# A change to a kernel

A Trainium2 kernel in Tile for eight cores. Each change is traced through the code before it is run; then its result is given, and at the end why.

## The inputs

From the reference program:

~~~python
kernel_name = 'mk_cond_seq_d2_seqx_r2_972a48'
~~~

The reference program's inputs, by name, type and shape, before any split over the cores:

~~~text
x: bfloat16 [8, 512, 512]
cond_256: bfloat16 [8, 128]
L0_cond_attn_gamma_w: bfloat16 [512, 128]
L0_cond_attn_beta_w: bfloat16 [512, 128]
L0_cond_W_q: bfloat16 [512, 512]
L0_cond_W_k: bfloat16 [512, 512]
L0_cond_W_v: bfloat16 [512, 512]
L0_cond_W_o: bfloat16 [512, 512]
L0_cond_attn_alpha_w: bfloat16 [512, 128]
L0_cond_ffn_gamma_w: bfloat16 [512, 128]
L0_cond_ffn_beta_w: bfloat16 [512, 128]
L0_cond_gate_w: bfloat16 [2048, 512]
L0_cond_hidden_w: bfloat16 [2048, 512]
L0_cond_out_w: bfloat16 [512, 2048]
L0_cond_out_b: bfloat16 [512]
L0_cond_ffn_alpha_w: bfloat16 [512, 128]
L1_cond_norm_w: bfloat16 [512, 128]
L1_cond_up_w: bfloat16 [4096, 512]
L1_cond_down_w: bfloat16 [512, 2048]
~~~

## The kernel

This version passes the check below. Lines that stand in the diff are not repeated here, as marked.

~~~python
from concourse import mybir
import concourse.bass as bass
from concourse.masks import make_identity
AF = mybir.ActivationFunctionType
ALU = mybir.AluOpType
AX = mybir.AxisListType
ET = mybir.EngineType
BF = mybir.dt.bfloat16
F16 = mybir.dt.float16
F32 = mybir.dt.float32
def input_shard_spec():
    return {
        "x": (("core_a", "core_b", "hbm"), None, None),
        "cond_256": (("core_a", "core_b", "hbm"), None),
    }
def kernel(tc, ins, outs):
    nc = tc.nc
    P = 128
    SC = float((16 / 512) ** 0.5)
    x = ins["x"]
    cond = ins["cond_256"]
    out = outs[0]
    from contextlib import ExitStack
    with ExitStack() as es:
# ... lines 25 to 44 stand in the diff
        load_mod("L0_cond_attn_beta_w")
        def wtile(key, rows):
            return wp.tile([P, 4, rows], BF, name="w_" + key)
        wA = wp.tile([P, 4, 4, 512], BF, tag="wA", name="wA")
        WqT, WkT, WvT, WoT = (wA[:, i] for i in range(4))
        gT = wtile("gate", 2048)
        hT_w = wtile("hid", 2048)
        upT = wtile("up", 4096)
        outT = wp.tile([P, 16, 512], BF, name="w_out")
        dnT = wp.tile([P, 16, 512], BF, name="w_dn")
# ... lines 55 to 62 stand in the diff
            return f
        def thunk_cols(dst, key, c0, n):
# ... lines 65 to 99 stand in the diff
                nc.vector.tensor_scalar(out=cv[:, 16:20], in0=pc[:, 0:4], scalar1=1.0, scalar2=None, op0=ALU.add)
            else:
# ... lines 102 to 302 stand in the diff
            for t in range(4):
                cc.remote_dma_broadcast_einops(every[t], mine[:, t, :], remote_sem=sems[t], repeat="R p f -> S p R f")
            for t in range(4):
                cc.wait_inc(sems[t], 16, acquire=[every[t]])
        for t in range(4):
            nc.sync.dma_start(out=out[:, t * 128:(t + 1) * 128, :].rearrange("r p d -> p r d"), in_=every[t])
~~~

## The check

Each version is built for the chip and then run in the instruction-level simulator with its race detector on. The run must end, and the outputs must be finite and agree with the reference within bounds. A version can fail by a data race, a semaphore race, a deadlock, NaN or inf, wrong values, a read of memory that it has not written, or a refusal by the build. The simulator fills memory that was never written with NaN and refuses most reads of bytes that still belong to an earlier tile. Tile gives a tile its slot at its first write; tiles of one tag take their slots in the order in which the code first writes them, while other ready work may be reordered; a deadlock over slots is found when the kernel is built. The race detector takes semaphore waits and drains, with what follows from them, as order. Queue order serves between TensorE's matmuls and transposes, except in the row-tile case below; on another engine it does not order a compute instruction's write after an earlier compute instruction's read, whatever the distance. It also counts as data races, when nothing orders them, two engines on one PSUM bank and 32-partition quadrant, reads included; two matmuls from different row tiles of one tiling mode into one bank and quadrant; and two Pool instructions in which different Q7 cores both read or both write the same 16 partitions, the cores being counted from each operand's start partition. A wait on an engine's compute instruction covers its earlier compute instructions. Most reads of SBUF or PSUM bytes last written under another tensor's name are refused, padding included.

## Change 1, to the kernel above

~~~diff
--- before.py
+++ after.py
@@ -25,20 +25,20 @@
         wp = es.enter_context(tc.sbuf_pool(name="wp", bufs=1))
         sp = es.enter_context(tc.sbuf_pool(name="sp", bufs=1))
         rp = es.enter_context(tc.sbuf_pool(name="rp", bufs=2))
-        pp = es.enter_context(tc.sbuf_pool(name="pp", bufs=3))
-        ps_s = es.enter_context(tc.psum_pool(name="ps_s", bufs=3))
+        pp = es.enter_context(tc.sbuf_pool(name="pp", bufs=4))
+        ps_s = es.enter_context(tc.psum_pool(name="ps_s", bufs=2))
         ps_o = es.enter_context(tc.psum_pool(name="ps_o", bufs=1))
         ps_t = es.enter_context(tc.psum_pool(name="ps_t", bufs=1))
-        ps_m = es.enter_context(tc.psum_pool(name="ps_m", bufs=3))
-        es.enter_context(tc.manual_schedule(engines={ET.SP}))
+        ps_m = es.enter_context(tc.psum_pool(name="ps_m", bufs=2))
+        es.enter_context(tc.manual_schedule())
         xs = sp.tile([P, 4, 512], BF, name="xs")
         tT = sp.tile([P, 1], BF, name="tT")
-        nc.scalar.dma_start(out=xs[:], in_=x[0].rearrange("(t p) d -> p t d", p=P))
         nc.scalar.dma_start(out=tT[:], in_=cond.rearrange("b c -> c b"))
+        nc.sync.dma_start(out=xs[:], in_=x[0].rearrange("(t p) d -> p t d", p=P))
         outb = sp.tile([P, 512], BF, name="outb")
         modw = {}
         def load_mod(key):
-            t = sp.tile([P, 512], BF, tag="modw", bufs=4, name="mw_" + key)
+            t = sp.tile([P, 512], BF, name="mw_" + key)
             nc.sync.dma_start_transpose(out=t[:].rearrange("p (a r) -> p a r", a=1), in_=ins[key][:, :])
             modw[key] = t
         load_mod("L0_cond_attn_gamma_w")
@@ -55,8 +55,6 @@
         nc.sync.dma_start_transpose(out=WqT, in_=ins["L0_cond_W_q"][:, :])
         nc.sync.dma_start_transpose(out=WkT, in_=ins["L0_cond_W_k"][:, :])
         nc.sync.dma_start_transpose(out=WvT, in_=ins["L0_cond_W_v"][:, :])
-        nc.sync.dma_start_transpose(out=WoT, in_=ins["L0_cond_W_o"][:, :])
-        load_mod("L0_cond_attn_alpha_w")
         def thunk_rows(dst, key, r0, n):
             def f():
                 nc.sync.dma_start_transpose(out=dst[:, :, r0:r0 + n], in_=ins[key][r0:r0 + n, :])
@@ -65,35 +63,44 @@
             def f():
                 nc.sync.dma_start_transpose(out=dst[:, c0:c0 + n, :], in_=ins[key][:, c0 * 128:(c0 + n) * 128])
             return f
-        queue = []
-        queue.append(lambda: [load_mod(k) for k in ("L0_cond_ffn_gamma_w", "L0_cond_ffn_beta_w", "L0_cond_ffn_alpha_w", "L1_cond_norm_w")])
+        def mods(*keys):
+            return lambda: [load_mod(k) for k in keys]
+        load = {}
+        def when(n, *fs):
+            load.setdefault(n, []).extend(fs)
+        G = lambda r, n: thunk_rows(gT, "L0_cond_gate_w", r, n)
+        H = lambda r, n: thunk_rows(hT_w, "L0_cond_hidden_w", r, n)
+        U = lambda r, n: thunk_rows(upT, "L1_cond_up_w", r, n)
+        when(-1, mods("L0_cond_attn_alpha_w"), lambda: nc.sync.dma_start_transpose(out=WoT, in_=ins["L0_cond_W_o"][:, :]), G(0, 512))
+        when(3, mods("L0_cond_ffn_gamma_w", "L0_cond_ffn_beta_w"))
+        when(5, H(0, 512))
+        when(9, G(512, 512))
+        when(13, H(512, 512))
+        when(17, G(1024, 512))
+        when(19, H(1024, 512))
+        when(21, G(1536, 512))
+        when(23, H(1536, 512))
+        when(31, mods("L0_cond_ffn_alpha_w", "L1_cond_norm_w"), thunk_cols(outT, "L0_cond_out_w", 0, 8), thunk_cols(outT, "L0_cond_out_w", 8, 8))
+        when(32, thunk_cols(dnT, "L1_cond_down_w", 0, 8), thunk_cols(dnT, "L1_cond_down_w", 8, 8))
         for i in range(4):
-            queue.append(thunk_rows(gT, "L0_cond_gate_w", i * 512, 512))
-            queue.append(thunk_rows(hT_w, "L0_cond_hidden_w", i * 512, 512))
-        for i in range(4):
-            queue.append(thunk_cols(outT, "L0_cond_out_w", i * 4, 4))
-        for i in range(8):
-            queue.append(thunk_rows(upT, "L1_cond_up_w", (i // 2) * 512 + (i % 2) * 2048, 512))
-        for i in range(4):
-            queue.append(thunk_cols(dnT, "L1_cond_down_w", i * 4, 4))
-        def pop(n):
-            for _ in range(n):
-                if queue:
-                    queue.pop(0)()
+            when(33, U(2048 + i * 512, 512), U(i * 512, 512))
+        mhalf = sp.tile([P, 4], F32, name="mhalf")
+        nc.gpsimd.memset(mhalf[:], -0.5)
         ident = sp.tile([P, P], F16, name="ident")
         make_identity(nc, ident[:])
-        mhalf = sp.tile([P, 4], F32, name="mhalf")
-        nc.gpsimd.memset(mhalf[:], -0.5)
         ones_f = sp.tile([P, P], F32, name="ones_f")
         nc.gpsimd.memset(ones_f[:], 1.0)
         m1536 = sp.tile([P, 1], F32, name="m1536")
         nc.gpsimd.memset(m1536[:], -1536.0)
         trep = sp.tile([P, P], BF, name="trep")
-        nc.vector.tensor_scalar(out=trep[:], in0=ones_f[:], scalar1=tT[:, 0:1], scalar2=None, op0=ALU.mult)
         nc.gpsimd.dma_start(out=outb[:], in_=ins["L0_cond_out_b"].rearrange("(a d) -> a d", a=1).broadcast_to([P, 512]))
+        def mm_tile(name):
+            return ps_m.tile([P, 512], F32, tag="mm", name=name)
+        def pair_tile(name):
+            return ps_s.tile([P, 2, 512], F32, tag="s", name=name)
         cv = sp.tile([P, 20], F32, name="cv")
         def modvec(i, key):
-            pc = ps_m.tile([P, 512], F32, tag="mm", name="pc")
+            pc = mm_tile("pc")
             for c in range(4):
                 nc.tensor.matmul(pc[:, c:c + 1], lhsT=modw[key][:, c * 128:(c + 1) * 128], rhs=tT[:, 0:1], start=True, stop=True)
             if i == 4:
@@ -102,201 +109,370 @@
                 nc.vector.tensor_copy(cv[:, 4 * i:4 * i + 4], pc[:, 0:4])
         def alphavec(key, name):
             a = sp.tile([P, 512], F32, name=name)
-            pc = ps_m.tile([P, 512], F32, tag="mm", name="pca")
+            pc = mm_tile("pca")
             nc.tensor.matmul(pc[:], lhsT=trep[:], rhs=modw[key][:], start=True, stop=True)
-            nc.scalar.copy(a[:], pc[:])
+            nc.vector.tensor_copy(a[:], pc[:])
             return a
-        def rstd_of(src, name):
+        h1T = sp.tile([P, 4, 512], F16, tag="hT", name="h1T")
+        xn0 = sp.tile([P, 4, 512], F16, tag="V", name="xn0")
+        ss0 = sp.tile([P, 8], F32, name="ss0")
+        for t in range(4):
             junk = rp.tile([P, 512], BF, tag="junk", name="junk")
-            ss = rp.tile([P, 2], F32, tag="ss", bufs=4, name="ss")
-            nc.scalar.activation(out=junk[:], in_=src, func=AF.Square, accum_out=ss[:, 0:1])
-            nc.gpsimd.tensor_scalar(out=ss[:, 1:2], in0=ss[:, 0:1], scalar1=1.0 / 512, scalar2=1e-6, op0=ALU.mult, op1=ALU.add)
-            rs = rp.tile([P, 1], F32, tag="rs", bufs=4, name="rs")
-            nc.gpsimd.tensor_tensor(out=rs[:], in0=ss[:, 1:2], in1=mhalf[:, 0:1], op=ALU.pow)
-            return rs
-        def norm_T(src_of, tiles, dst, col0, gcol, bcol):
-            n = len(tiles)
-            for i, t in enumerate(tiles):
-                rs = rstd_of(src_of(t), "n")
-                xn = rp.tile([P, 512], F16, tag="xn", name="xn")
-                nc.vector.tensor_scalar(out=xn[:], in0=src_of(t), scalar1=rs[:, 0:1], scalar2=None, op0=ALU.mult)
-                pt = ps_t.tile([P, 4, 128], F16, tag="pt", name="pt")
-                for c in range(4):
-                    nc.tensor.transpose(out=pt[:, c, :], in_=xn[:, c * 128:(c + 1) * 128], identity=ident[:])
-                for c in range(4):
-                    o = dst[:, c, col0 + i * 128:col0 + (i + 1) * 128]
-                    if bcol is None:
-                        nc.scalar.activation(out=o, in_=pt[:, c, :], func=AF.Copy, scale=cv[:, gcol + c:gcol + c + 1])
-                    else:
-                        nc.scalar.activation(out=o, in_=pt[:, c, :], func=AF.Identity, scale=cv[:, gcol + c:gcol + c + 1], bias=cv[:, bcol + c:bcol + c + 1])
+            if t % 2 == 0:
+                nc.scalar.activation(out=junk[:], in_=xs[:, t, :], func=AF.Square, accum_out=ss0[:, t:t + 1])
+            else:
+                nc.vector.tensor_tensor_reduce(out=junk[:], in0=xs[:, t, :], in1=xs[:, t, :], scale=1.0, scalar=0.0, op0=ALU.mult, op1=ALU.add, accum_out=ss0[:, t:t + 1])
+        nc.gpsimd.tensor_scalar(out=ss0[:, 4:8], in0=ss0[:, 0:4], scalar1=1.0 / 512, scalar2=1e-6, op0=ALU.mult, op1=ALU.add)
+        rs0 = sp.tile([P, 4], F32, name="rs0")
+        nc.gpsimd.tensor_tensor(out=rs0[:], in0=ss0[:, 4:8], in1=mhalf[:], op=ALU.pow)
+        nc.vector.tensor_scalar(out=trep[:], in0=ones_f[:], scalar1=tT[:, 0:1], scalar2=None, op0=ALU.mult)
         modvec(0, "L0_cond_attn_gamma_w")
         modvec(1, "L0_cond_attn_beta_w")
-        h1T = sp.tile([P, 4, 512], F16, tag="hT", name="h1T")
-        norm_T(lambda t: xs[:, t, :], range(4), h1T, 0, 0, 4)
+        for t in range(4):
+            if t == 3:
+                nc.scalar.activation(out=xn0[:, t, :], in_=xs[:, t, :], func=AF.Copy, scale=rs0[:, t:t + 1])
+            else:
+                nc.vector.tensor_scalar(out=xn0[:, t, :], in0=xs[:, t, :], scalar1=rs0[:, t:t + 1], scalar2=None, op0=ALU.mult)
+        for c2 in range(2):
+            ptp = pair_tile("pt0")
+            for c in (2 * c2, 2 * c2 + 1):
+                pt = ptp[:, c % 2, :].bitcast(F16)
+                for t in range(4):
+                    nc.tensor.transpose(out=pt[:, t * 128:(t + 1) * 128], in_=xn0[:, t, c * 128:(c + 1) * 128], identity=ident[:])
+                src = pt[:, 0:512]
+                if c % 2 == 0:
+                    nc.scalar.activation(out=h1T[:, c, :], in_=src, func=AF.Identity, scale=cv[:, c:c + 1], bias=cv[:, 4 + c:5 + c])
+                else:
+                    nc.vector.tensor_scalar(out=h1T[:, c, :], in0=src, scalar1=cv[:, c:c + 1], scalar2=cv[:, 4 + c:5 + c], op0=ALU.mult, op1=ALU.add)
+        for f in load[-1]:
+            f()
+        tab = {}
+        def at(n, kind, fn):
+            tab.setdefault((n, kind), []).append(fn)
         QT = sp.tile([P, 4, 512], F16, name="QT")
         KT = sp.tile([P, 4, 512], F16, name="KT")
         V = sp.tile([P, 4, 512], F16, tag="V", name="V")
-        def proj_q(g):
-            p = ps_m.tile([P, 512], F32, tag="mm", name="pq")
-            for c in range(4):
-                nc.tensor.matmul(p[:], lhsT=WqT[:, c, g * 128:(g + 1) * 128], rhs=h1T[:, c, :], start=c == 0, stop=c == 3)
-            nc.scalar.activation(out=QT[:, g, :], in_=p[:], func=AF.Copy, scale=SC)
-        def proj_k(g):
-            p = ps_m.tile([P, 512], F32, tag="mm", name="pk")
-            for c in range(4):
-                nc.tensor.matmul(p[:], lhsT=WkT[:, c, g * 128:(g + 1) * 128], rhs=h1T[:, c, :], start=c == 0, stop=c == 3)
-            nc.scalar.copy(KT[:, g, :], p[:])
-        def proj_v(t):
-            p = ps_m.tile([P, 512], F32, tag="mm", name="pv")
-            for c in range(4):
-                nc.tensor.matmul(p[:], lhsT=h1T[:, c, t * 128:(t + 1) * 128], rhs=WvT[:, c, :], start=c == 0, stop=c == 3)
-            nc.vector.tensor_copy(V[:, t, :], p[:])
+        st = {}
+        def proj(n, kind, g, evac):
+            def pe():
+                p = st[kind, g] = mm_tile("p" + kind)
+                for c in range(4):
+                    if kind == "v":
+                        nc.tensor.matmul(p[:], lhsT=h1T[:, c, g * 128:(g + 1) * 128], rhs=WvT[:, c, :], start=c == 0, stop=c == 3)
+                    else:
+                        W = WqT if kind == "q" else WkT
+                        nc.tensor.matmul(p[:], lhsT=W[:, c, g * 128:(g + 1) * 128], rhs=h1T[:, c, :], start=c == 0, stop=c == 3)
+            def ev():
+                p = st.pop((kind, g))
+                if kind == "q":
+                    nc.scalar.activation(out=QT[:, g, :], in_=p[:], func=AF.Copy, scale=SC)
+                else:
+                    d = KT if kind == "k" else V
+                    (nc.scalar.copy if evac == "act" else nc.vector.tensor_copy)(d[:, g, :], p[:])
+            if n is None:
+                pe()
+                ev()
+            else:
+                at(n, "pe", pe)
+                at(n + 1, "act" if kind == "q" else evac, ev)
+        proj(None, "q", 0, "act")
+        proj(None, "k", 0, "dve")
+        proj(0, "q", 1, "act")
+        proj(0, "k", 1, "dve")
+        proj(1, "v", 0, "dve")
+        proj(2, "q", 2, "act")
+        proj(2, "k", 2, "dve")
+        proj(3, "v", 1, "dve")
+        proj(4, "q", 3, "act")
+        proj(4, "k", 3, "dve")
+        proj(5, "v", 2, "dve")
+        proj(6, "v", 3, "dve")
         x1 = sp.tile([P, 4, 512], F32, name="x1")
         x2 = x1
         h2T = sp.tile([P, 4, 512], F16, name="h2T")
-        woF = sp.tile([P, 4, 512], F16, name="woF")
-        def attn_group(qt, g, rsum):
-            nm = rp.tile([P, 4], F32, tag="nm", bufs=4, name="nm")
-            pr = pp.tile([P, 4, 512], F16, tag="pr", name="pr")
-            for j in range(4):
-                s = ps_s.tile([P, 512], F32, tag="s", name="s")
-                nc.tensor.matmul(s[:], lhsT=QT[32 * j:32 * j + 32, g, qt * 128:(qt + 1) * 128], rhs=KT[32 * j:32 * j + 32, g, :], start=True, stop=True)
-                nc.vector.tensor_reduce(out=nm[:, j:j + 1], in_=s[:], axis=AX.X, op=ALU.max, negate=True)
-                nc.scalar.activation(out=pr[:, j, :], in_=s[:], func=AF.Exp, bias=nm[:, j:j + 1], scale=1.0, accum_out=rsum[:, 4 * g + j:4 * g + j + 1])
-            pT = pp.tile([P, 16, 128], F16, tag="pT", name="pT")
-            nc.sync.dma_start_transpose(out=pT[:], in_=pr[:].rearrange("p a b -> p (a b)"))
-            return pT
-        def av_group(po, g, pT):
-            for j in range(4):
-                h = 4 * g + j
-                for kt in range(4):
-                    nc.tensor.matmul(po[:, h * 32:(h + 1) * 32], lhsT=pT[:, j * 4 + kt, :], rhs=V[:, kt, h * 32:(h + 1) * 32], start=kt == 0, stop=kt == 3)
-        def attn_finish(qt, po, rsum):
-            rec = rp.tile([P, 16], F32, tag="rec", name="rec")
-            nc.vector.reciprocal(rec[:], rsum[:])
-            o = rp.tile([P, 512], F16, tag="xn", name="osb")
-            nc.vector.tensor_tensor(out=o[:].rearrange("p (h d) -> p h d", h=16), in0=po[:].rearrange("p (h d) -> p h d", h=16),
-                                    in1=rec[:].rearrange("p (h a) -> p h a", a=1).broadcast_to([P, 16, 32]), op=ALU.mult)
-            pt = ps_t.tile([P, 4, 128], F16, tag="pt", name="pto")
-            for c in range(4):
-                nc.tensor.transpose(out=pt[:, c, :], in_=o[:, c * 128:(c + 1) * 128], identity=ident[:])
-            oT = rp.tile([P, 4, 128], F16, tag="oT", name="oT")
-            nc.scalar.copy(oT[:], pt[:])
-            py = ps_m.tile([P, 512], F32, tag="mm", name="py")
-            for c in range(4):
-                nc.tensor.matmul(py[:], lhsT=oT[:, c, :], rhs=woF[:, c, :], start=c == 0, stop=c == 3)
-            nc.vector.tensor_tensor(out=x1[:, qt, :], in0=py[:], in1=xs[:, qt, :], op=ALU.add)
-        for g in range(4):
-            proj_q(g)
-            proj_k(g)
-        for t in range(4):
-            proj_v(t)
-        pop(1)
-        for qt in range(4):
-            rsum = rp.tile([P, 16], F32, tag="rsum", name="rsum")
-            po = ps_o.tile([P, 512], F32, tag="po", name="po")
-            for g in range(4):
-                pT = attn_group(qt, g, rsum)
-                av_group(po, g, pT)
-                pop(1 if qt < 3 else 2)
-            if qt == 0:
-                a_bc = alphavec("L0_cond_attn_alpha_w", "a_bc")
+        h3T = sp.tile([P, 4, 512], F16, tag="hT", name="h3T")
+        bc = {}
+        fb = sp.tile([P, 512], F32, name="fb")
+        at(8, "pe", lambda: bc.update(a=alphavec("L0_cond_attn_alpha_w", "a_bc")))
+        def ffmods():
+            modvec(2, "L0_cond_ffn_gamma_w")
+            modvec(3, "L0_cond_ffn_beta_w")
+        at(13, "pe", ffmods)
+        def late_mods():
+            bc.update(f=alphavec("L0_cond_ffn_alpha_w", "f_bc"))
+            modvec(4, "L1_cond_norm_w")
+            nc.gpsimd.tensor_tensor(out=fb[:], in0=outb[:], in1=bc["f"][:], op=ALU.mult)
+            nc.gpsimd.tensor_scalar(out=bc["f"][:], in0=bc["f"][:], scalar1=0.5, scalar2=None, op0=ALU.mult)
+        at(45, "pe", late_mods)
+        def add_fb(t):
+            return lambda: nc.gpsimd.tensor_tensor(out=x1[:, t, :], in0=x1[:, t, :], in1=fb[:], op=ALU.add)
+        for t in range(4):
+            at(46 + t, "dve", add_fb(t))
+        rsums = {}
+        pos = {}
+        pTs = {}
+        prs = {}
+        def s_pair(n):
+            i, half = n // 2, n % 2
+            qt, g = i // 4, i % 4
+            if half == 0:
+                prs[i] = pp.tile([P, 4, 512], F16, tag="pr", bufs=3, name="pr")
+            if i % 4 == 0 and half == 0:
+                rsums[qt] = rp.tile([P, 16], F32, tag="rsum", name="rsum")
+            s = pair_tile("s")
+            nm = rp.tile([P, 2], F32, tag="nm", bufs=4, name="nm")
+            for jj in range(2):
+                j = 2 * half + jj
+                nc.tensor.matmul(s[:, jj, :], lhsT=QT[32 * j:32 * j + 32, g, qt * 128:(qt + 1) * 128], rhs=KT[32 * j:32 * j + 32, g, :], start=True, stop=True)
+            nc.vector.tensor_reduce(out=nm[:], in_=s[:], axis=AX.X, op=ALU.max, negate=True)
+            return s, nm
+        def exp_pair(n, s, nm):
+            i, half = n // 2, n % 2
+            qt, g = i // 4, i % 4
+            for jj in range(2):
+                j = 2 * half + jj
+                nc.scalar.activation(out=prs[i][:, j, :], in_=s[:, jj, :], func=AF.Exp, bias=nm[:, jj:jj + 1], scale=1.0, accum_out=rsums[qt][:, 4 * g + j:4 * g + j + 1])
+            if half == 1:
+                pTs[i] = pp.tile([P, 16, 128], F16, tag="pT", bufs=4, name="pT")
+                nc.sync.dma_start_transpose(out=pTs[i][:], in_=prs.pop(i)[:].rearrange("p a b -> p (a b)"))
+        def av_group(i):
+            def f():
+                qt, g = i // 4, i % 4
+                if g == 0:
+                    pos[qt] = ps_o.tile([P, 512], F32, tag="po", name="po")
+                po, pT = pos[qt], pTs.pop(i)
+                for j in range(4):
+                    h = 4 * g + j
+                    for kt in range(4):
+                        nc.tensor.matmul(po[:, h * 32:(h + 1) * 32], lhsT=pT[:, j * 4 + kt, :], rhs=V[:, kt, h * 32:(h + 1) * 32], start=kt == 0, stop=kt == 3)
+            return f
+        for i in range(16):
+            at({0: 7, 1: 7, 2: 8}.get(i, 2 * i + 4), "pe", av_group(i))
+        def norm_chain(n, t, dst, gcol, bcol):
+            d = {}
+            def sq():
+                junk = rp.tile([P, 512], BF, tag="junk", name="junk")
+                ss = rp.tile([P, 2], F32, tag="ss", bufs=4, name="ss")
+                nc.scalar.activation(out=junk[:], in_=x1[:, t, :], func=AF.Square, accum_out=ss[:, 0:1])
+                nc.gpsimd.tensor_scalar(out=ss[:, 1:2], in0=ss[:, 0:1], scalar1=1.0 / 512, scalar2=1e-6, op0=ALU.mult, op1=ALU.add)
+                rs = d["rs"] = rp.tile([P, 1], F32, tag="rs", bufs=4, name="rs")
+                nc.gpsimd.tensor_tensor(out=rs[:], in0=ss[:, 1:2], in1=mhalf[:, 0:1], op=ALU.pow)
+            def xn():
+                x = d["xn"] = rp.tile([P, 512], F16, tag="xn", name="xn")
+                nc.vector.tensor_scalar(out=x[:], in0=x1[:, t, :], scalar1=d["rs"][:, 0:1], scalar2=None, op0=ALU.mult)
+            def tr():
+                pt = d["pt"] = ps_t.tile([P, 8, 128], F16, tag="pt", name="pt")
                 for c in range(4):
-                    nc.gpsimd.tensor_tensor(out=woF[:, c, :], in0=WoT[:, c, :], in1=a_bc[:], op=ALU.mult)
-                f_bc = alphavec("L0_cond_ffn_alpha_w", "f_bc")
-                modvec(2, "L0_cond_ffn_gamma_w")
-                modvec(3, "L0_cond_ffn_beta_w")
-                modvec(4, "L1_cond_norm_w")
-            attn_finish(qt, po, rsum)
-            norm_T(lambda t: x1[:, t, :], [qt], h2T, qt * 128, 8, 12)
-        pop(100)
-        fb = sp.tile([P, 512], F32, name="fb")
-        nc.gpsimd.tensor_tensor(out=fb[:], in0=outb[:], in1=f_bc[:], op=ALU.mult)
-        for c in range(16):
-            nc.gpsimd.tensor_tensor(out=outT[:, c, :].bitcast(F16), in0=outT[:, c, :], in1=f_bc[:], op=ALU.mult)
-        gtall = wp.tile([P, 2, 16, 256], BF, tag="wA", name="gtall")
-        def ffn(half):
-            t0 = half * 256
-            gt = gtall[:, half]
-            for fc in range(8):
-                pg = ps_m.tile([P, 2, 256], F32, tag="mm", name="pg")
-                ph = ps_m.tile([P, 2, 256], F32, tag="mm", name="ph")
-                for k in range(2):
-                    f = (fc * 2 + k) * 128
-                    for c in range(4):
-                        nc.tensor.matmul(pg[:, k, :], lhsT=gT[:, c, f:f + 128], rhs=h2T[:, c, t0:t0 + 256], start=c == 0, stop=c == 3)
-                sil = rp.tile([P, 2, 256], F32, tag="sil", name="sil")
-                nc.scalar.activation(out=sil[:], in_=pg[:], func=AF.Silu)
-                for k in range(2):
-                    f = (fc * 2 + k) * 128
-                    for c in range(4):
-                        nc.tensor.matmul(ph[:, k, :], lhsT=hT_w[:, c, f:f + 128], rhs=h2T[:, c, t0:t0 + 256], start=c == 0, stop=c == 3)
-                nc.vector.tensor_tensor(out=gt[:, fc * 2:fc * 2 + 2, :], in0=ph[:], in1=sil[:], op=ALU.mult)
-            for i in range(2):
-                t = half * 2 + i
-                xb = rp.tile([P, 512], F32, tag="xb", name="xb")
-                nc.gpsimd.tensor_tensor(out=xb[:], in0=x1[:, t, :], in1=fb[:], op=ALU.add)
-                py = ps_m.tile([P, 512], F32, tag="mm", name="pf")
+                    nc.tensor.transpose(out=pt[:, c, :], in_=d["xn"][:, c * 128:(c + 1) * 128], identity=ident[:])
+            def raw():
+                raw = rp.tile([P, 4, 128], F16, tag="raw", name="raw")
+                nc.scalar.copy(raw[:], d["pt"][:, 0:4, :])
+                for c in range(4):
+                    o = dst[:, c, t * 128:(t + 1) * 128]
+                    if bcol is None:
+                        nc.gpsimd.tensor_scalar(out=o, in0=raw[:, c, :], scalar1=cv[:, gcol + c:gcol + c + 1], scalar2=None, op0=ALU.mult)
+                    else:
+                        nc.gpsimd.tensor_scalar(out=o, in0=raw[:, c, :], scalar1=cv[:, gcol + c:gcol + c + 1], scalar2=cv[:, bcol + c:bcol + c + 1], op0=ALU.mult, op1=ALU.add)
+            at(n, "act", sq)
+            at(n + 1, "dve", xn)
+            at(n + 2, "pe", tr)
+            at(n + 3, "act", raw)
+        def attn_finish(qt, n):
+            d = {}
+            def nrm():
+                rec = rp.tile([P, 16], F32, tag="rec", name="rec")
+                nc.vector.reciprocal(rec[:], rsums[qt][:])
+                o = d["o"] = rp.tile([P, 512], F16, tag="xn", name="osb")
+                nc.vector.tensor_tensor(out=o[:].rearrange("p (h d) -> p h d", h=16), in0=pos[qt][:].rearrange("p (h d) -> p h d", h=16),
+                                        in1=rec[:].rearrange("p (h a) -> p h a", a=1).broadcast_to([P, 16, 32]), op=ALU.mult)
+            def tr():
+                pt = d["pt"] = ps_t.tile([P, 8, 128], F16, tag="pt", name="pto")
+                for c in range(4):
+                    nc.tensor.transpose(out=pt[:, c, :], in_=d["o"][:, c * 128:(c + 1) * 128], identity=ident[:])
+            def cp():
+                oT = d["oT"] = rp.tile([P, 4, 128], F16, tag="oT", name="oT")
+                nc.scalar.copy(oT[:], d["pt"][:, 0:4, :])
+            def op():
+                py = d["py"] = ps_t.tile([P, 512], F32, tag="pt", name="py")
+                for c in range(4):
+                    nc.tensor.matmul(py[:], lhsT=d["oT"][:, c, :], rhs=WoT[:, c, :], start=c == 0, stop=c == 3)
+            def res():
+                tmp = rp.tile([P, 512], F32, tag="tmp", name="tmp")
+                nc.vector.tensor_tensor(out=tmp[:], in0=d["py"][:], in1=bc["a"][:], op=ALU.mult)
+                nc.gpsimd.tensor_tensor(out=x1[:, qt, :], in0=tmp[:], in1=xs[:, qt, :], op=ALU.add)
+            at(n + 1, "dve", nrm)
+            at(n + 2, "pe", tr)
+            at(n + 3, "act", cp)
+            at(n + 3, "pe", op)
+            at(n + 4, "dve", res)
+            norm_chain(n + 5, qt, h2T, 8, 12)
+        gtall = wp.tile([P, 4, 16, 128], BF, name="gtall", tag="wA")
+        def ffn_chunk(t, fc, n, n2):
+            t0 = t * 128
+            d = {}
+            def mm(key, W):
+                def f():
+                    p = d[key] = mm_tile(key).rearrange("p (a b) -> p a b", a=4) if False else ps_m.tile([P, 4, 128], F32, tag="mm", name=key)
+                    for k in range(4):
+                        r = (fc * 4 + k) * 128
+                        for c in range(4):
+                            nc.tensor.matmul(p[:, k, :], lhsT=W[:, c, r:r + 128], rhs=h2T[:, c, t0:t0 + 128], start=c == 0, stop=c == 3)
+                return f
+            def tanh():
+                th = d["th"] = rp.tile([P, 4, 128], F32, tag="sil", name="th")
+                nc.scalar.activation(out=th[:], in_=d["pg"][:], func=AF.Tanh, scale=0.5)
+            def u():
+                nc.vector.scalar_tensor_tensor(out=d["th"][:], in0=d["th"][:], scalar=1.0, in1=d["pg"][:], op0=ALU.add, op1=ALU.mult)
+            def g():
+                nc.vector.tensor_tensor(out=gtall[:, t, 4 * fc:4 * fc + 4, :], in0=d["ph"][:], in1=d["th"][:], op=ALU.mult)
+            at(n, "pe", mm("pg", gT))
+            at(n + 1, "act", tanh)
+            at(n + 1, "dve2", u)
+            at(n2, "pe", mm("ph", hT_w))
+            at(n2 + 1, "dve", g)
+        def ffn_out(t, n):
+            d = {}
+            def mm(f0):
+                def f():
+                    if f0 == 0:
+                        d["py"] = mm_tile("pyo")
+                    for f in range(f0, f0 + 8):
+                        nc.tensor.matmul(d["py"][:], lhsT=gtall[:, t, f, :], rhs=outT[:, f, :], start=f == 0, stop=f == 15)
+                return f
+            def res():
+                tmp = rp.tile([P, 512], F32, tag="tmp", name="tmpo")
+                nc.vector.tensor_tensor(out=tmp[:], in0=d["py"][:], in1=bc["f"][:], op=ALU.mult)
+                nc.gpsimd.tensor_tensor(out=x2[:, t, :], in0=tmp[:], in1=x1[:, t, :], op=ALU.add)
+            at(n, "pe", mm(0))
+            at(n + 1, "pe", mm(8))
+            at(n + 2, "dve", res)
+            norm_chain(n + 3, t, h3T, 16, None)
+        for t in range(4):
+            attn_finish(t, 8 * t + 10)
+            for fc in range(4):
+                ffn_chunk(t, fc, 8 * t + 19 + 2 * fc, 8 * t + 20 + 2 * fc)
+        OUT0 = 51
+        for t in range(4):
+            ffn_out(t, OUT0 + 2 * t)
+        ab = sp.tile([P, 8], F32, name="ab")
+        asum = sp.tile([P, 1], F32, name="asum")
+        wm = sp.tile([P, 1], F32, name="wm")
+        ws = sp.tile([P, 1], F32, name="ws")
+        def wq_abs(i):
+            def f():
+                jb = rp.tile([P, 1024], BF, tag="wa", bufs=1, name="jb")
+                nc.scalar.activation(out=jb[:], in_=dnT[:, 2 * i:2 * i + 2, :].rearrange("p a b -> p (a b)"), func=AF.Abs, accum_out=ab[:, i:i + 1])
+            return f
+        def wq_scale():
+            nc.vector.tensor_reduce(out=asum[:], in_=ab[:], axis=AX.X, op=ALU.add)
+            pws = mm_tile("pws")
+            nc.tensor.matmul(pws[:, 0:1], lhsT=ones_f[:], rhs=asum[:], start=True, stop=True)
+            nc.vector.tensor_scalar(out=wm[:], in0=pws[:, 0:1], scalar1=1.0 / (512 * 2048), scalar2=1e-5, op0=ALU.mult, op1=ALU.max)
+            nc.vector.reciprocal(ws[:], wm[:])
+        def wq_round(i):
+            def f():
+                wa = rp.tile([P, 1024], F16, tag="wa", bufs=1, name="wa")
+                src = dnT[:, 2 * i:2 * i + 2, :].rearrange("p a b -> p (a b)")
+                nc.vector.tensor_scalar(out=wa[:], in0=src, scalar1=ws[:, 0:1], scalar2=1536.0, op0=ALU.mult, op1=ALU.add)
+                nc.vector.tensor_scalar(out=wa[:], in0=wa[:], scalar1=1535.0, scalar2=1537.0, op0=ALU.max, op1=ALU.min)
+                nc.vector.tensor_scalar(out=src, in0=wa[:], scalar1=-1536.0, scalar2=None, op0=ALU.add)
+            return f
+        for i in range(8):
+            at(44 + i, "act", wq_abs(i))
+            at(54 + i, "dve2", wq_round(i))
+        at(53, "dve2", wq_scale)
+        mine = sp.tile([P, 4, 512], BF, tag="V", name="mine")
+        L1S = OUT0 + 8
+        def l1(t):
+            b = L1S + 4 * t
+            d = {}
+            def up(s):
+                def f():
+                    if s == 0:
+                        d["hb"] = pp.tile([P, 2048], BF, tag="pr", bufs=3, name="hb")
+                        d["am"] = rp.tile([P, 4], F32, tag="am", name="am")
+                        d["am4"] = rp.tile([P, 4], F32, tag="am4", name="am4")
+                    p = d["p", s] = pair_tile("pgl")
+                    for half, off in ((0, 2048), (1, 0)):
+                        for c in range(4):
+                            nc.tensor.matmul(p[:, half, :], lhsT=h3T[:, c, t * 128:(t + 1) * 128], rhs=upT[:, c, off + s * 512:off + (s + 1) * 512], start=c == 0, stop=c == 3)
+                return f
+            def gelu(s):
+                def f():
+                    ge = d["ge"] = rp.tile([P, 512], F32, tag="sil", name="ge")
+                    nc.scalar.activation(out=ge[:], in_=d["p", s][:, 0, :], func=AF.Gelu)
+                return f
+            def mul(s):
+                def f():
+                    hb, am4 = d["hb"], d["am4"]
+                    nc.vector.tensor_tensor(out=hb[:, s * 512:(s + 1) * 512], in0=d["p", s][:, 1, :], in1=d["ge"][:], op=ALU.mult)
+                    nc.vector.tensor_reduce(out=am4[:, s:s + 1], in_=hb[:, s * 512:(s + 1) * 512], axis=AX.X, op=ALU.max, apply_absolute_value=True)
+                return f
+            def quant():
+                am, am4, hb = d["am"], d["am4"], d["hb"]
+                nc.vector.tensor_reduce(out=am[:, 0:1], in_=am4[:], axis=AX.X, op=ALU.max)
+                nc.vector.tensor_scalar(out=am[:, 1:2], in0=am[:, 0:1], scalar1=1e-5, scalar2=1.0 / 127, op0=ALU.max, op1=ALU.mult)
+                nc.vector.reciprocal(am[:, 2:3], am[:, 1:2])
+                nc.vector.tensor_tensor(out=am[:, 3:4], in0=am[:, 1:2], in1=wm[:], op=ALU.mult)
+                hq = d["hq"] = hb[:].bitcast(F16)
+                nc.vector.tensor_scalar(out=hq, in0=hb[:], scalar1=am[:, 2:3], scalar2=1536.0, op0=ALU.mult, op1=ALU.add)
+                d["hqT"] = pp.tile([P, 16, 128], BF, tag="pT", bufs=4, name="hqT")
+            def tq(q):
+                def f():
+                    pt = d["pt", q] = (ps_t if q == 0 else ps_o).tile([P, 8, 128], F16, tag="pt" if q == 0 else "po", name="ptq")
+                    for k in range(8):
+                        nc.tensor.transpose(out=pt[:, k, :], in_=d["hq"][:, (8 * q + k) * 128:(8 * q + k + 1) * 128], identity=ident[:])
+                return f
+            def ev(q, eng):
+                def f():
+                    o, i = d["hqT"][:, 8 * q:8 * q + 8, :], d["pt", q][:]
+                    if eng == "act":
+                        nc.scalar.activation(out=o, in_=i, func=AF.Identity, bias=m1536[:, 0:1], scale=1.0)
+                    else:
+                        nc.vector.tensor_scalar(out=o, in0=i, scalar1=-1536.0, scalar2=None, op0=ALU.add)
+                return f
+            def down():
+                py = d["py"] = mm_tile("pd")
                 for f in range(16):
-                    nc.tensor.matmul(py[:], lhsT=gt[:, f, i * 128:(i + 1) * 128], rhs=outT[:, f, :].bitcast(F16), start=f == 0, stop=f == 15)
-                nc.vector.tensor_tensor(out=x2[:, t, :], in0=py[:], in1=xb[:], op=ALU.add)
-        ffn(0)
-        ffn(1)
-        ab = sp.tile([P, 8], F32, name="ab")
-        for i in range(8):
-            jb = rp.tile([P, 1024], BF, tag="jb", bufs=1, name="jb")
-            nc.scalar.activation(out=jb[:], in_=dnT[:, 2 * i:2 * i + 2, :].rearrange("p a b -> p (a b)"), func=AF.Abs, accum_out=ab[:, i:i + 1])
-        asum = sp.tile([P, 1], F32, name="asum")
-        nc.vector.tensor_reduce(out=asum[:], in_=ab[:], axis=AX.X, op=ALU.add)
-        pws = ps_m.tile([P, 512], F32, tag="mm", name="pws")
-        nc.tensor.matmul(pws[:, 0:1], lhsT=ones_f[:], rhs=asum[:], start=True, stop=True)
-        wm = sp.tile([P, 1], F32, name="wm")
-        nc.vector.tensor_scalar(out=wm[:], in0=pws[:, 0:1], scalar1=1.0 / (512 * 2048), scalar2=1e-5, op0=ALU.mult, op1=ALU.max)
-        ws = sp.tile([P, 1], F32, name="ws")
-        nc.vector.reciprocal(ws[:], wm[:])
-        for i in range(8):
-            wa = rp.tile([P, 1024], F16, tag="wa", bufs=1, name="wa")
-            src = dnT[:, 2 * i:2 * i + 2, :].rearrange("p a b -> p (a b)")
-            dst = src
-            nc.gpsimd.tensor_scalar(out=wa[:], in0=src, scalar1=ws[:, 0:1], scalar2=1536.0, op0=ALU.mult, op1=ALU.add)
-            nc.gpsimd.tensor_scalar(out=wa[:], in0=wa[:], scalar1=1535.0, scalar2=1537.0, op0=ALU.max, op1=ALU.min)
-            nc.gpsimd.tensor_scalar(out=dst, in0=wa[:], scalar1=-1536.0, scalar2=None, op0=ALU.add)
-        h3T = sp.tile([P, 4, 512], F16, tag="hT", name="h3T")
-        mine = sp.tile([P, 4, 512], BF, tag="V", name="mine")
-        def l1(t):
-            norm_T(lambda tt: x2[:, tt, :], [t], h3T, t * 128, 16, None)
-            hb = pp.tile([P, 2048], BF, tag="pr", name="hb")
-            am = rp.tile([P, 4], F32, tag="am", name="am")
-            am4 = rp.tile([P, 4], F32, tag="am4", name="am4")
+                    nc.tensor.matmul(py[:], lhsT=d["hqT"][:, f, :], rhs=dnT[:, f, :], start=f == 0, stop=f == 15)
+            def fin():
+                nc.vector.scalar_tensor_tensor(out=mine[:, t, :], in0=d["py"][:], scalar=d["am"][:, 3:4], in1=x2[:, t, :], op0=ALU.mult, op1=ALU.add)
             for s in range(4):
-                pg = ps_m.tile([P, 512], F32, tag="mm", name="pgl")
-                for c in range(4):
-                    nc.tensor.matmul(pg[:], lhsT=h3T[:, c, t * 128:(t + 1) * 128], rhs=upT[:, c, 2048 + s * 512:2048 + (s + 1) * 512], start=c == 0, stop=c == 3)
-                ge = rp.tile([P, 512], F32, tag="sil", name="ge")
-                nc.scalar.activation(out=ge[:], in_=pg[:], func=AF.Gelu)
-                pv = ps_m.tile([P, 512], F32, tag="mm", name="pvl")
-                for c in range(4):
-                    nc.tensor.matmul(pv[:], lhsT=h3T[:, c, t * 128:(t + 1) * 128], rhs=upT[:, c, s * 512:(s + 1) * 512], start=c == 0, stop=c == 3)
-                nc.vector.tensor_tensor(out=hb[:, s * 512:(s + 1) * 512], in0=pv[:], in1=ge[:], op=ALU.mult)
-                nc.vector.tensor_reduce(out=am4[:, s:s + 1], in_=hb[:, s * 512:(s + 1) * 512], axis=AX.X, op=ALU.max, apply_absolute_value=True)
-            nc.vector.tensor_reduce(out=am[:, 0:1], in_=am4[:], axis=AX.X, op=ALU.max)
-            nc.vector.tensor_scalar(out=am[:, 1:2], in0=am[:, 0:1], scalar1=1e-5, scalar2=1.0 / 127, op0=ALU.max, op1=ALU.mult)
-            nc.vector.reciprocal(am[:, 2:3], am[:, 1:2])
-            nc.vector.tensor_tensor(out=am[:, 3:4], in0=am[:, 1:2], in1=wm[:], op=ALU.mult)
-            hq = hb[:].bitcast(F16)
-            nc.vector.tensor_scalar(out=hq, in0=hb[:], scalar1=am[:, 2:3], scalar2=1536.0, op0=ALU.mult, op1=ALU.add)
-            hqT = pp.tile([P, 16, 128], BF, tag="pT", name="hqT")
-            for q in range(4):
-                pt = ps_t.tile([P, 4, 128], F16, tag="pt", name="ptq")
-                for k in range(4):
-                    nc.tensor.transpose(out=pt[:, k, :], in_=hq[:, (4 * q + k) * 128:(4 * q + k + 1) * 128], identity=ident[:])
-                nc.scalar.activation(out=hqT[:, 4 * q:4 * q + 4, :], in_=pt[:], func=AF.Identity, bias=m1536[:, 0:1], scale=1.0)
-            py = ps_m.tile([P, 512], F32, tag="mm", name="pd")
-            for f in range(16):
-                nc.tensor.matmul(py[:], lhsT=hqT[:, f, :], rhs=dnT[:, f, :], start=f == 0, stop=f == 15)
-            nc.vector.scalar_tensor_tensor(out=mine[:, t, :], in0=py[:], scalar=am[:, 3:4], in1=x2[:, t, :], op0=ALU.mult, op1=ALU.add)
+                at(b + s, "pe", up(s))
+                at(b + s + 1, "act", gelu(s))
+                at(b + s + 1, "dve2", mul(s))
+            at(b + 4, "dve2", quant)
+            if t < 3:
+                at(b + 5, "pe", tq(0))
+                at(b + 6, "act", ev(0, "act"))
+                at(b + 6, "pe", tq(1))
+                at(b + 7, "act", ev(1, "act"))
+                at(b + 7, "pe", down)
+                at(b + 8, "dve", fin)
+            else:
+                at(b + 5, "pe", tq(0))
+                at(b + 5, "pe", tq(1))
+                at(b + 6, "act", ev(0, "act"))
+                at(b + 6, "dve", ev(1, "dve"))
+                at(b + 6, "pe", down)
+                at(b + 7, "dve", fin)
         for t in range(4):
             l1(t)
+        def run(n, kind):
+            for f in tab.pop((n, kind), ()):
+                f()
+        for n in range(L1S + 24):
+            if n < 32:
+                s, nm = s_pair(n)
+            run(n, "dve")
+            run(n, "act")
+            run(n, "dve2")
+            if n < 32:
+                exp_pair(n, s, nm)
+            for f in load.pop(n, ()):
+                f()
+            run(n, "pe")
+        assert len(tab) == 0, list(tab)
         every = [(gT if t < 2 else hT_w)[:, 2 * (t % 2):2 * (t % 2) + 2, :].rearrange("p a (b d) -> p (a b) d", d=512) for t in range(4)]
         with tc.collective(replica_groups=[list(range(8))], shared_outs=every, sems=4) as cc:
             sems = cc.sems
~~~

### Trace

1. Hunks in diff order.
- Pools: `pp` bufs 3 to 4, `ps_s` and `ps_m` 3 to 2, and `manual_schedule()` without an engine set. `xs` moves to the SP queue, and `modw` tiles get their own names.
- Loads: `queue`/`pop` is replaced by a `load` table keyed by step.
- Preamble: batched statistics in `ss0`/`rs0`, `xn0` on tag "V", and transposes in bitcast pair tiles on tag "s".
- Most of the projections, attention, norms and FFN become closures in `tab`, run step by step.
- `woF` is removed: alpha is now applied to `py`, and `WoT` is read directly.
- `gtall` on tag "wA" is now `[P, 4, 16, 128]`; Silu becomes Tanh with a 0.5 folded into `f_bc`.
- Weight quantisation, `l1` and the tail become steps as well.

2. PSUM space. A `[P, 2, 512]` F32 pair is 4 KiB, two banks; bufs=2 gives 4 banks. `ps_o` takes 1, `ps_t` 1 and `ps_m` 2. The total is 8 banks, and the Trainium skill's PSUM page gives 8. This fits exactly.

3. SBUF in bytes per partition.
- `wp`: wA 16384 (shared with gtall), gate 16384, hid 16384, up 32768, out 16384, dn 16384 = 114688.
- `sp`: xs 4096, tT 32, outb 1024, seven `mw_` 7168, mhalf 32, ident 256, ones_f 512, m1536 32, trep 256, cv 96, a_bc and f_bc 4096, hT 4096, V 4096, ss0 and rs0 64, QT and KT 8192, x1 8192, h2T 4096, fb 2048, ab/asum/wm/ws 128 = 48512.
- `rp`: junk 2048, ss and rs 256, xn 2048, raw 2048, rec 128, oT 2048, tmp 4096, sil 4096, wa 2048, am and am4 128, nm 128, rsum 128 = 19200.
- `pp`: pr 3 × 4096 + pT 4 × 4096 = 28672.
The sum is 211072. The SBUF page's usable figure is about 208 KiB, about 212,800 bytes. It fits with about 1,700 to spare, on the printed tiles.

4. Are weights requested before use? `G(0, 512)` goes out at -1 and `H(0, 512)` at 5; chunk (0,0) uses them at 19 and 20. For fc=3, `G(1536,512)` is at 21 and used at 25; H at 23 and used at 26. `outT` is at 31, used at 51; `dnT` at 32, first used at 44; `upT` at 33, used at 59. The ffn gamma and beta modules load at 3 and are used at 13. Every load precedes its read in code.

5. Arithmetic. Silu(g) = 0.5·g·(1 + tanh(g/2)). `u` forms (th + 1)·pg, and `g` multiplies by `ph`. `late_mods` computes `fb` from the unhalved `f_bc` first, then halves it. `add_fb` at 46..49 comes after the last h2T norm: for t=3, `sq` is at 39 and `xn` at 40. The FFN residual comes at 53 and later. The values agree.

6. Small PSUM tags by hand. Tag "mm" has two slots: `pg` written at 19, read at 20; `ph` written at 20, read at 21 in "dve", before the next `pg` in "pe" of 21. Tag "pt" has one: `pto` written at 12, read at 13 in "act", `py` written in "pe" of 13, read at 14, `pt` written at 17. Tag "po": av(0..3) at 7, 7, 8, 10, `nrm` reads at 11, av(4) writes at 12. None of these needs a slot before its last reader is issued.

7. SBUF tags in `pp`. pT tiles appear at 1, 3, 5, 7; av(0) and av(1) run in "pe" of 7; the fifth pT comes at 9. Four slots are enough. For tag "hT", `h1T` is last read by `proj(6, "v", 3)`, and `h3T` is first written from the norm chain beginning at 54. For tag "V", `xn0` is last read before step 0, V is first written at 2, and `mine` at 67 follows the last AV at 34. All in order.

8. Tag "wA", pool `wp`, bufs=1. The first tile is `wA`, and `WqT, WkT, WvT, WoT = (wA[:, i] for i in range(4))` are slices of that single tile. The second is `gtall = wp.tile([P, 4, 16, 128], BF, name="gtall", tag="wA")`. When is each used?
- `gtall` is first written by `g`: `at(n2 + 1, "dve", g)`. For t=0, fc=0, n2 = 20, so this is step 21, "dve".
- `WoT` is read by `op`: `rhs=WoT[:, c, :]`, at `at(n + 3, "pe", op)` with n = 8t + 10. That is steps 13, 21, 29 and 37.
So at step 21 "dve" the sole slot must change owner while three `op` calls are still to come; the earliest of them is in "pe" of step 21, and the last is in step 37.

9. Can `gtall` get its slot earlier or elsewhere? The slot is given at the first write, not at the tile() call, and the tag has one slot. `wA` is released only after all of its accessors, including the `op` matmuls of t=3. So the VectorE write of step 21 waits for the PE matmul of step 37.

10. Does that matmul depend on the write? It takes `d["oT"]`, copied from the transpose of `d["o"]`, which `nrm` writes on VectorE at step 35. With `es.enter_context(tc.manual_schedule())` no engine is exempted, so VectorE keeps code order and step 35 sits behind step 21. The cycle is: gtall write (21) waits for release of wA, for op t=3 (37), for nrm t=3 (35), which is behind gtall write (21). Even the t=1 case is stuck behind it: its residual `res` at 22 is later on VectorE.

11. Could reordering escape? Were VectorE free to reorder, attention could finish before the FFN. Here the FFN of tile 0 is interleaved ahead of the attention end of tiles 1 to 3, and the order is manual. In the earlier code `gtall` was written only after the `for qt in range(4)` loop, and `WoT` was consumed by `woF` at qt = 0. Removing `woF` extended the life of `wA` to step 37.

12. Remaining places. `tensor_tensor_reduce` and `scalar_tensor_tensor` each have at most one PSUM tensor input; Pool instructions touch only SBUF. The `bitcast(F16)` transposes write even, aligned runs. No earlier refusal appears.

13. Weighing. The cycle on tag "wA" holds on every schedule, and a deadlock over slots is found when the kernel is built, before any value is computed. The forecast is a deadlock, with `gtall`'s first write waiting for `wA`.

Verdict before the run: it deadlocks (chance of passing: 4 in 100).

### Result

The version deadlocked.

~~~text
concourse.bass_interp.DeadlockException: Deadlock detected!
Tile gtall_228 (needed by I-736, InstTensorTensor from kernel.py::327) is waiting for a slot of tag 'wA' of pool 'wp' (bufs=1); all of that tag's slots are held by wA_129.
Tile ph_796 (needed by I-797, InstMatmult from kernel.py::319) is waiting for a slot of tag 'mm' of pool 'ps_m' (bufs=2); all of that tag's slots are held by pg_744, ph_709.
If the tiles on a line above must be live at the same time, raise bufs= for their tag or give some of them another tag.
Core 0, ins I-771, InstTensorReduce from kernel.py::227 deadlocked waiting for instruction I-736, InstTensorTensor from kernel.py::327 to start in instruction I-771
Core 0, ins I-773, InstTensorTensor from kernel.py::301 deadlocked waiting for instruction I-771, InstTensorReduce from kernel.py::227 to start in instruction I-773
Core 0, ins I-774, InstTensorTensor from kernel.py::302 deadlocked waiting for instruction I-773, InstTensorTensor from kernel.py::301 to complete in instruction I-774
Core 0, ins I-777, InstTensorScalarPtr from kernel.py::325 deadlocked waiting for instruction I-773, InstTensorTensor from kernel.py::301 to start in instruction I-777
Core 0, ins I-778, InstActivation from kernel.py::234 deadlocked waiting for instruction I-771, InstTensorReduce from kernel.py::227 to complete in instruction I-778
Core 0, ins I-779, InstActivation from kernel.py::234 deadlocked waiting for instruction I-771, InstTensorReduce from kernel.py::227 to complete in instruction I-779
Core 0, ins I-779, InstActivation from kernel.py::234 deadlocked waiting for instruction I-778, InstActivation from kernel.py::234 to start in instruction I-779
Core 0, ins I-798, InstMatmult from kernel.py::319 deadlocked waiting for instruction I-797, InstMatmult from kernel.py::319 to start in instruction I-798
Core 0, ins I-799, InstMatmult from kernel.py::319 deadlocked waiting for instruction I-798, InstMatmult from kernel.py::319 to start in instruction I-799
[cut]
~~~

## Trying a fix

Steps 8 to 10 found it: `gtall_228` (I-736) wants the slot held by `wA_129`, and the reduction I-771 queues behind I-736. The tag 'mm' line is likely a consequence, since `ph_709` awaits the blocked multiply. `WoT` needs a release separate from `WqT`'s, `WkT`'s and `WvT`'s.

~~~diff
--- before.py
+++ after.py
@@ -46,6 +46,6 @@
         def wtile(key, rows):
             return wp.tile([P, 4, rows], BF, name="w_" + key)
-        wA = wp.tile([P, 4, 4, 512], BF, tag="wA", name="wA")
-        WqT, WkT, WvT, WoT = (wA[:, i] for i in range(4))
+        wA = [wp.tile([P, 4, 512], BF, tag="wA", bufs=4, name="wA_" + k) for k in ("q", "k", "v", "o")]
+        WqT, WkT, WvT, WoT = (w[:] for w in wA)
         gT = wtile("gate", 2048)
         hT_w = wtile("hid", 2048)
@@ -307,5 +307,5 @@
             at(n + 4, "dve", res)
             norm_chain(n + 5, qt, h2T, 8, 12)
-        gtall = wp.tile([P, 4, 16, 128], BF, name="gtall", tag="wA")
+        gtall = [wp.tile([P, 16, 128], BF, tag="wA", bufs=4, name="gtall" + str(t)) for t in range(4)]
         def ffn_chunk(t, fc, n, n2):
             t0 = t * 128
@@ -325,5 +325,5 @@
                 nc.vector.scalar_tensor_tensor(out=d["th"][:], in0=d["th"][:], scalar=1.0, in1=d["pg"][:], op0=ALU.add, op1=ALU.mult)
             def g():
-                nc.vector.tensor_tensor(out=gtall[:, t, 4 * fc:4 * fc + 4, :], in0=d["ph"][:], in1=d["th"][:], op=ALU.mult)
+                nc.vector.tensor_tensor(out=gtall[t][:, 4 * fc:4 * fc + 4, :], in0=d["ph"][:], in1=d["th"][:], op=ALU.mult)
             at(n, "pe", mm("pg", gT))
             at(n + 1, "act", tanh)
@@ -338,5 +338,5 @@
                         d["py"] = mm_tile("pyo")
                     for f in range(f0, f0 + 8):
-                        nc.tensor.matmul(d["py"][:], lhsT=gtall[:, t, f, :], rhs=outT[:, f, :], start=f == 0, stop=f == 15)
+                        nc.tensor.matmul(d["py"][:], lhsT=gtall[t][:, f, :], rhs=outT[:, f, :], start=f == 0, stop=f == 15)
                 return f
             def res():
~~~

Four slots of 4096 bytes keep the tag at 16384. The q, k and v weights are last read at steps 4, 4 and 6, the o weights at 37; the four gate tiles are first written at 21, 29, 37 and 45, so each finds a released slot. A recount of the other tags shows no late reader. The remaining risk is a race or wrong value in the rewritten steps that the deadlock hid; passing is likely. Chance of passing: 82 in 100.

The patched version passed the check.

The run confirms that four slots, each released by its own tile, remove the deadlock, and that no fault hidden behind it fails the check; the patched version was not run on a chip. Its hunks were tested only together. The patch cures the fault, adds no order and keeps the interleaving and the space. A separate `WoT` tile beside the old tag would also part the lifetimes, but its 4096 bytes exceed step 3's margin of about 1,700.

## Why change 1 failed

A slot is released only after every accessor of its tile, and `WqT, WkT, WvT, WoT = (wA[:, i] for i in range(4))` made four weights one tile. A reader of any slice therefore held all 16384 bytes.

Before the change three things protected the tag: `woF` consumed `WoT` at `qt == 0`, `gtall` was written only after the `qt` loop, and `manual_schedule(engines={ET.SP})` left VectorE and TensorE free to reorder.

On a chip. The build stops while the instructions are being ordered, so no program exists and nothing reaches a chip.

The trace in hindsight. Steps 8 to 10 decided it, and they hold: the single `wA` slot, `g` at step 21, `op` as late as 37, and `nrm` for the last tile at 35, behind `g` in code order. Recounted: 8 PSUM banks, 211072 bytes, the load steps, and the `pT`, `po` and `pt` turns all hold. Step 13 says too much with "holds on every schedule": the cycle of step 10 needs VectorE to keep code order, which `manual_schedule()` imposes. Step 1 misnames the `modw` change: the names were there before, and what goes is the shared tag `modw`. Step 6 clears `mm` in code order; the message's `mm` line is a result of the stuck write, and the patched version passed with that tag unchanged. Step 11 is wrong that freeing VectorE alone would let attention finish: each `ph` is read only by its `gtall` write, so the `ph` tiles of steps 20 and 22 would hold both `mm` slots, and TensorE in code order would stop at the `pg` of step 23, ahead of the `op` calls of steps 29 and 37. This follows from the code; no such version was run. Step 3's margin shows why it matters that the patched version leaves the size of tag `wA` as it was.

To carry over. When a change interleaves phases under a manual schedule, take each tag with more tiles than slots and list every reader of every slice of the older tile whose slot a newer tile needs. If one of them cannot run until the newer tile's first write has, whether through an engine kept in code order or through another slot that the write must free, the build deadlocks.
